# A change to a kernel

A Trainium2 kernel in Tile for eight cores. Each change is traced through the code before it is run; then its result is given, and at the end why.

## The inputs

From the reference program:

~~~python
kernel_name = 'mk_xattn_seq_d2_seqx_r2_c9be3d'
~~~

The reference program's inputs, by name, type and shape, before any split over the cores:

~~~text
x: bfloat16 [8, 100, 512]
ctx_1024: bfloat16 [8, 722, 512]
L0_xattn_wq: bfloat16 [512, 512]
L0_xattn_bq: bfloat16 [512]
L0_xattn_wk: bfloat16 [512, 512]
L0_xattn_bk: bfloat16 [512]
L0_xattn_wv: bfloat16 [512, 512]
L0_xattn_bv: bfloat16 [512]
L0_xattn_wo: bfloat16 [512, 512]
L0_xattn_bo: bfloat16 [512]
L0_xattn_ln1_g: bfloat16 [512]
L0_xattn_ln1_b: bfloat16 [512]
L0_xattn_ln2_g: bfloat16 [512]
L0_xattn_ln2_b: bfloat16 [512]
L0_xattn_w1: bfloat16 [512, 2048]
L0_xattn_b1: bfloat16 [2048]
L0_xattn_w2: bfloat16 [2048, 512]
L0_xattn_b2: bfloat16 [512]
L1_xattn_Wq: bfloat16 [512, 1024]
L1_xattn_Wk: bfloat16 [512, 1024]
L1_xattn_Wv: bfloat16 [512, 1024]
L1_xattn_Wfc: bfloat16 [1024, 512]
L1_xattn_gamma: bfloat16 [512]
L1_xattn_beta: bfloat16 [512]
~~~

## The kernel

This version passes the check below.

~~~python
from concourse import mybir
from concourse.libnrt import PhysicalAddress, get_dma_mask_from_physical, logical_to_physical_core_id
BF = mybir.dt.bfloat16
F32 = mybir.dt.float32
ACT = mybir.ActivationFunctionType
OP = mybir.AluOpType
AX = mybir.AxisListType
ENG = mybir.EngineType
SQ, SK, E = 100, 722, 512
SKP = 768
KT = 6
KN = [128] * 5 + [82]
TABLE = "natural_log_exp_and_others"
def input_shard_spec():
    b = ("core_a", "core_b", "hbm")
    return {"x": (b, None, None), "ctx_1024": (b, None, None)}
def kernel(tc, ins, outs):
    nc = tc.nc
    from contextlib import ExitStack
    from itertools import chain
    with ExitStack() as es:
        cst = es.enter_context(tc.sbuf_pool(name="cst", bufs=1))
        wk_ = es.enter_context(tc.sbuf_pool(name="work", bufs=3))
        ps1 = es.enter_context(tc.psum_pool(name="ps1", bufs=2))
        psS = es.enter_context(tc.psum_pool(name="psS", bufs=4))
        es.enter_context(tc.manual_schedule(engines={ENG.PE, ENG.Activation, ENG.DVE}))
        def T(shape, dt, name):
            return cst.tile(shape, dt, name=name)
        def P1T():
            return ps1.tile([128, 2, 512], F32, name="p1")
        def S(shape=(128, 512), dt=F32):
            return psS.tile(list(shape), dt, name="s")
        craw = T([128, KT, E], BF, "craw")
        xs = T([128, E], BF, "xs")
        ctx = ins["ctx_1024"]
        nc.sync.dma_start(out=craw[:, 0, :], in_=ctx[0, 0:128, :])
        nc.scalar.dma_start(out=craw[:, 1, :], in_=ctx[0, 128:256, :])
        nc.scalar.dma_start(out=craw[:, 2, :], in_=ctx[0, 256:384, :])
        nc.scalar.dma_start(out=craw[:, 3:5, :], in_=ctx[0, 384:640, :].rearrange("(t p) d -> p t d", p=128))
        def wtile(key, kt, n):
            return T([128, kt, n], BF, "w_" + key), ins[key][:, :].rearrange("(k p) n -> p k n", p=128)
        wk, wk_d = wtile("L0_xattn_wk", 4, 512)
        wq, wq_d = wtile("L0_xattn_wq", 4, 512)
        wv, wv_d = wtile("L0_xattn_wv", 4, 512)
        wo, wo_d = wtile("L0_xattn_wo", 4, 512)
        w1, w1_d = wtile("L0_xattn_w1", 4, 2048)
        w2, w2_d = wtile("L0_xattn_w2", 16, 512)
        Wk = [T([128, 4, 512], BF, f"Wk{i}") for i in range(2)]
        Wk_d = ins["L1_xattn_Wk"][:, :].rearrange("(k p) n -> p k n", p=128)
        Wq, Wq_d = wtile("L1_xattn_Wq", 4, 1024)
        Wv, Wv_d = wtile("L1_xattn_Wv", 4, 1024)
        Wf, Wf_d = wtile("L1_xattn_Wfc", 8, 512)
        for i in range(2):
            nc.sync.dma_start(out=Wv[:, 2 * i : 2 * i + 2, 0:512], in_=Wv_d[:, 2 * i : 2 * i + 2, 0:512])
        nc.sync.dma_start(out=craw[:82, 5, :], in_=ctx[0, 640:722, :])
        nc.sync.dma_start(out=xs[:SQ, :], in_=ins["x"][0, :, :])
        nc.sync.dma_start(out=Wk[0][:], in_=Wk_d[:, :, 0:512])
        nc.sync.dma_start(out=wk[:], in_=wk_d)
        nc.sync.dma_start(out=wq[:], in_=wq_d)
        nc.sync.dma_start(out=wv[:], in_=wv_d)
        nc.sync.dma_start(out=Wk[1][:], in_=Wk_d[:, :, 512:1024])
        nc.sync.dma_start(out=Wv[:, :, 512:1024], in_=Wv_d[:, :, 512:1024])
        nc.sync.dma_start(out=wo[:], in_=wo_d)
        nc.sync.dma_start(out=w1[:], in_=w1_d)
        nc.sync.dma_start(out=w2[:], in_=w2_d)
        nc.sync.dma_start(out=Wq[:], in_=Wq_d)
        nc.sync.dma_start(out=Wf[:], in_=Wf_d)
        prmA = T([8, 128], BF, "prmA")
        prmC = T([12, 128], BF, "prmC")
        prmB = T([24, 128], BF, "prmB")
        for i, nme in enumerate(["ln1_g", "ln1_b"]):
            nc.scalar.dma_start(out=prmA[4 * i : 4 * i + 4, :], in_=ins["L0_xattn_" + nme][:].rearrange("(a b) -> a b", b=128))
        nc.scalar.preload_act_table_set(TABLE)
        ident = T([128, 128], BF, "ident")
        nc.gpsimd.memset(ident[:], 0.0)
        nc.gpsimd.affine_select(
            out=ident[:], in_=ident[:], compare_op=OP.not_equal, fill=1.0, base=0, pattern=[[-1, 128]], channel_multiplier=1
        )
        ones = T([1, 128], BF, "ones")
        nc.gpsimd.memset(ones[:], 1.0)
        eps_t = {}
        for e in (1e-5, 1e-6):
            t = T([128, 1], F32, "eps%d" % len(eps_t))
            nc.gpsimd.memset(t[:], e)
            eps_t[e] = t
        mv = T([128, KT + 1, 2], F32, "mv")
        nc.gpsimd.memset(mv[:], 1.0)
        for i, nme in enumerate(["bk", "bq", "bv"]):
            nc.gpsimd.dma_start(out=prmC[4 * i : 4 * i + 4, :], in_=ins["L0_xattn_" + nme][:].rearrange("(a b) -> a b", b=128))
        def bload(key):
            t = T([128, E], BF, "b_" + key)
            nc.gpsimd.dma_start(out=t[:], in_=ins[key][:].partition_broadcast(128))
            return t
        for i, (nme, r0, nr) in enumerate([("ln2_g", 0, 4), ("ln2_b", 4, 4), ("b1", 8, 16)]):
            nc.gpsimd.dma_start(out=prmB[r0 : r0 + nr, :], in_=ins["L0_xattn_" + nme][:].rearrange("(a b) -> a b", b=128))
        K0T = T([128, 4, SKP], BF, "K0T")
        Q0T = T([128, 4, SQ], BF, "Q0T")
        V0 = T([128, KT, 16, 33], BF, "V0")
        K1T = T([128, 8, SKP], BF, "K1T")
        V1 = T([128, KT, 16, 65], BF, "V1")
        Q1T = T([128, 8, SQ], BF, "Q1T")
        nc.gpsimd.memset(K0T[:, :, SK:SKP], 0.0)
        nc.gpsimd.memset(K1T[:, :, SK:SKP], 0.0)
        nc.gpsimd.memset(V0[:, :, :, 32:33], 1.0)
        nc.gpsimd.memset(V1[:, :, :, 64:65], 1.0)
        sel0 = T([128, 128], BF, "sel0")
        nc.gpsimd.memset(sel0[:], 0.0)
        sel1 = T([128, 128], BF, "sel1")
        nc.gpsimd.memset(sel1[:], 0.0)
        for r in range(4):
            nc.gpsimd.memset(sel0[32 * r : 32 * r + 1, :], 1.0)
        for r in range(2):
            nc.gpsimd.memset(sel1[64 * r : 64 * r + 1, :], 1.0)
        NM = 4
        ms = []
        for i in range(NM):
            m = T([128, 128], BF, f"m{i}")
            nc.gpsimd.memset(m[:], 0.0)
            ms.append(m)
        NP = 4
        pTs = []
        for i in range(NP):
            p = T([128, 2, KT, 128], BF, f"pT{i}")
            nc.gpsimd.memset(p[:, :, :, SQ:128], 0.0)
            pTs.append(p)
        rows = T([1, 2, E], BF, "rows")
        nc.gpsimd.dma_start(out=rows[:, 0, :], in_=ins["L0_xattn_bo"][:].unsqueeze(0))
        b2B = bload("L0_xattn_b2")
        gaB = bload("L1_xattn_gamma")
        beB = bload("L1_xattn_beta")
        def rstd_of(out, var, eps):
            nc.scalar.activation(out, var, ACT.Ln, bias=eps_t[eps][: var.shape[0], :])
            nc.scalar.activation(out, out, ACT.Exp, scale=-0.5)
        every = T([128, 8, E], BF, "every")
        nc.gpsimd.memset(every[:SQ], 0.0)
        st = T([128, KT + 1, 6], F32, "st")
        rs = T([128, KT + 1, 1], F32, "rs")
        cn = T([128, KT, E], BF, "cn")
        xn = T([128, E], BF, "xn")
        cT = T([128, 4, SK], BF, "cT")
        nT = T([128, 4, SK], BF, "nT")
        def ln_stats(i, src, n):
            nc.vector.bn_stats(st[:n, i, :], src)
            nc.vector.bn_aggr(mv[:n, i, :], st[:n, i, :])
        def ln_apply(i, dst, src, n):
            nc.vector.tensor_scalar(dst, src, mv[:n, i, 0:1], rs[:n, i, :], OP.subtract, OP.mult)
        HK = [(0, 384), (384, 338)]
        def raw_tr(t):
            n = KN[t]
            ps = S((128, 4, 128), BF)
            for d in range(4):
                nc.tensor.transpose(ps[:, d, :n], craw[:n, t, d * 128 : (d + 1) * 128], ident[:n, :n])
            (nc.vector.tensor_copy if t < 2 else nc.scalar.copy)(cT[:, :, t * 128 : t * 128 + n], ps[:, :, :n])
        def ln_tr(hf, d, eng):
            k0, kw = HK[hf]
            ps = S((128, 384), BF)
            for t in range(3 * hf, 3 * hf + 3):
                n = KN[t]
                nc.tensor.transpose(
                    ps[:, t * 128 - k0 : t * 128 - k0 + n], cn[:n, t, d * 128 : (d + 1) * 128], ident[:n, :n]
                )
            if eng == 0:
                nc.vector.tensor_scalar(nT[:, d, k0 : k0 + kw], ps[:, :kw], G1[:, d : d + 1], B1[:, d : d + 1], OP.mult, OP.add)
            else:
                nc.scalar.activation(
                    nT[:, d, k0 : k0 + kw], ps[:, :kw], ACT.Identity, bias=B1[:, d : d + 1], scale=G1[:, d : d + 1]
                )
        def transp4(dst, src, scale=None, bias=None):
            ps = S((128, 4, 128), BF)
            for d in range(4):
                nc.tensor.transpose(ps[:, d, :SQ], src[:SQ, d * 128 : (d + 1) * 128], ident[:SQ, :SQ])
            if scale is None:
                nc.vector.tensor_copy(dst[:], ps[:, :, :SQ])
            else:
                for d in range(4):
                    nc.vector.tensor_scalar(
                        dst[:, d, :], ps[:, d, :SQ], scale[:, d : d + 1], bias[:, d : d + 1], OP.mult, OP.add
                    )
        def kproj(ps, j, w, src, hf):
            for d in range(4):
                yield nc.tensor.matmul(
                    ps, w[:, d, j * 128 : (j + 1) * 128], src[:, d, hf * 361 : hf * 361 + 361], start=d == 0, stop=d == 3
                )
        def vproj(ps, t, w, src, c0):
            for d in range(4):
                yield nc.tensor.matmul(
                    ps, src[:, d, t * 128 : t * 128 + KN[t]], w[:, d, c0 : c0 + 512], start=d == 0, stop=d == 3
                )
        def run(g):
            for _ in g:
                pass
        def k1_full(j):
            ps = P1T()
            for hf in range(2):
                run(kproj(ps[:, hf, :361], j % 4, Wk[j // 4], cT, hf))
            nc.scalar.copy(K1T[:, j, 0:SK].rearrange("p (h k) -> p h k", h=2), ps[:, :, :361])
        def bank(wide):
            if wide is None:
                return S()
            return P1T()[:, 0, :] if wide is True else wide
        def k1_half(j, hf, wide=None):
            ps = bank(wide)
            yield from kproj(ps[:, :361], j % 4, Wk[j // 4], cT, hf)
            nc.scalar.copy(K1T[:, j, hf * 361 : hf * 361 + 361], ps[:, :361])
        def k0_half(j, hf, wide=None):
            ps = bank(wide)
            yield from kproj(ps[:, :361], j, wk, nT, hf)
            nc.scalar.activation(K0T[:, j, hf * 361 : hf * 361 + 361], ps[:, :361], ACT.Identity, bias=BK[:, j : j + 1])
        def v1_half(t, hf, wide=None):
            n = KN[t]
            ps = bank(wide)
            yield from vproj(ps[:n, :], t, Wv, cT, hf * 512)
            nc.scalar.copy(V1[:n, t, hf * 8 : hf * 8 + 8, 0:64], ps[:n, :].rearrange("p (h e) -> p h e", e=64))
        def v0_one(t, _, wide=None):
            n = KN[t]
            ps = bank(wide)
            yield from vproj(ps[:n, :], t, wv, nT, 0)
            nc.scalar.copy(V0[:n, t, :, 0:32], ps[:n, :].rearrange("p (h e) -> p h e", e=32))
        def q_proj(dst, w, src, g, bias):
            ps = S((128, 4, 128), F32)
            for j in range(4):
                for d in range(4):
                    nc.tensor.matmul(
                        ps[:, j, :SQ], w[:, d, (g + j) * 128 : (g + j + 1) * 128], src[:, d, :], start=d == 0, stop=d == 3
                    )
            if bias is None:
                nc.vector.tensor_copy(dst[:, g : g + 4, :], ps[:, :, :SQ])
            else:
                nc.vector.tensor_tensor(
                    dst[:, g : g + 4, :], ps[:, :, :SQ], bias.unsqueeze(2).to_broadcast([128, 4, SQ]), OP.add
                )
        fill = []
        def unit(wide=None):
            f, a, b = fill.pop(0)
            return f(a, b, wide)
        def filler(k=1):
            for _ in range(k):
                if fill:
                    run(unit())
        warm = T([128, 512], BF, "warm")
        nc.vector.memset(warm[:], 0.0)
        wps = S()
        for i in range(5):
            nc.tensor.matmul(wps[:], warm[:, 0:128], warm[:])
        raw_tr(0)
        raw_tr(1)
        for t in range(5):
            ln_stats(t, craw[:, t, :], 128)
        run(v1_half(0, 0))
        raw_tr(2)
        run(v1_half(1, 0))
        raw_tr(3)
        raw_tr(4)
        run(v1_half(2, 0))
        raw_tr(5)
        rstd_of(rs[:, 0:3, 0], mv[:, 0:3, 1], 1e-5)
        run(v1_half(3, 0))
        ln_stats(5, craw[:82, 5, :], 82)
        ln_stats(6, xs[:SQ, :], SQ)
        for t in range(3):
            ln_apply(t, cn[:, t, :], craw[:, t, :], 128)
        pA_ps = S((128, 8), BF)
        nc.tensor.transpose(pA_ps[:, :8], prmA[:8, :], ident[:8, :8])
        PA = T([128, 8], F32, "PA")
        nc.vector.tensor_copy(PA[:], pA_ps[:, :8])
        G1, B1 = PA[:, 0:4], PA[:, 4:8]
        rstd_of(rs[:, 3:7, 0], mv[:, 3:7, 1], 1e-5)
        for t in range(3, 6):
            ln_apply(t, cn[: KN[t], t, :], craw[: KN[t], t, :], KN[t])
        ln_apply(6, xn[:SQ, :], xs[:SQ, :], SQ)
        run(v1_half(4, 0))
        for d in range(4):
            ln_tr(0, d, d % 2)
        run(v1_half(5, 0))
        k1_full(0)
        for d in range(4):
            ln_tr(1, d, d % 2)
        pC_ps = S((128, 12), BF)
        nc.tensor.transpose(pC_ps[:, :12], prmC[:12, :], ident[:12, :12])
        PC = T([128, 12], F32, "PC")
        nc.vector.tensor_copy(PC[:], pC_ps[:, :12])
        BK, BQ, BV = [PC[:, 4 * i : 4 * i + 4] for i in range(3)]
        xnT = T([128, 4, SQ], BF, "xnT")
        transp4(xnT, xn, G1, B1)
        k1_full(1)
        run(k0_half(0, 0))
        run(k0_half(0, 1))
        q_proj(Q0T, wq, xnT, 0, BQ)
        run(k1_half(2, 0))
        OT0 = T([128, 4, SQ], BF, "OT0")
        class Attn:
            def __init__(self, L):
                self.L = L
                self.QT, self.KT_, self.V, self.OT = (Q0T, K0T, V0, OT0) if L == 0 else (Q1T, K1T, V1, None)
                self.dh = 32 if L == 0 else 64
                self.R = 4 if L == 0 else 2
                self.sel = sel0 if L == 0 else sel1
                self.scale = 1.0 / 32**0.5 if L == 0 else 1.0 / 8.0
                self.copy = nc.scalar.copy if L else nc.vector.tensor_copy
                self.mT = {}
                self.oq = None
                self.ready = None
                self.OTs = {}
                self.done = []
                self.n = 0
            def loc(self, p, k):
                h = 2 * p + k
                return h // self.R, (h % self.R) * self.dh
            def p1(self, p, k):
                j, a = self.loc(p, k)
                m = ms[p % NM]
                tl = P1T()
                for hf in range(2):
                    yield nc.tensor.matmul(
                        tl[:SQ, hf, :361],
                        self.QT[a : a + self.dh, j, :],
                        self.KT_[a : a + self.dh, j, hf * 361 : hf * 361 + 361],
                    )
                nc.vector.tensor_reduce(m[:SQ, a : a + 1], tl[:SQ, :, :361], AX.XY, OP.max, negate=True)
            def mt(self, p, ps):
                m = ms[p % NM]
                nc.tensor.transpose(ps[:, :SQ], m[:SQ, :], ident[:SQ, :SQ])
                mT = wk_.tile([128, SQ], BF, name="mT")
                self.copy(mT[:], ps[:, :SQ])
                self.mT[p] = mT
            def mtfin(self, p):
                ps = S((128, 3, 128), BF)
                mo = cst.tile([128, 3, SQ], BF, name=f"mo{self.n}")
                self.n += 1
                lo = hi = 1
                if p is not None:
                    nc.tensor.transpose(ps[:, 0, :SQ], ms[p % NM][:SQ, :], ident[:SQ, :SQ])
                    self.mT[p] = mo[:, 0, :]
                    lo = 0
                for j, oq in self.done:
                    nc.tensor.transpose(ps[:, hi, :SQ], oq[:SQ].rearrange("p h e -> p (h e)"), ident[:SQ, :SQ])
                    self.OTs[j] = mo[:, hi, :]
                    hi += 1
                self.done = []
                nc.scalar.copy(mo[:, lo:hi, :], ps[:, lo:hi, :SQ])
            def p2(self, p, k, h, s=None):
                j, a = self.loc(p, k)
                dh = self.dh
                if s is None:
                    s = S()
                for i in range(3):
                    kt = 3 * h + i
                    yield nc.tensor.matmul(
                        s[:, i * SQ : (i + 1) * SQ],
                        self.KT_[a : a + dh, j, kt * 128 : kt * 128 + 128],
                        self.QT[a : a + dh, j, :],
                        start=i == 0,
                        stop=False,
                    )
                yield nc.tensor.matmul(
                    s[:, : 3 * SQ],
                    self.sel[a : a + dh, :],
                    self.mT[p][a : a + dh, :].unsqueeze(1).to_broadcast([dh, 3, SQ]),
                    start=False,
                    stop=True,
                )
                nc.scalar.activation(
                    pTs[p % NP][:, k, 3 * h : 3 * h + 3, :SQ],
                    s[:, : 3 * SQ].rearrange("p (k q) -> p k q", q=SQ),
                    ACT.Exp,
                    scale=self.scale,
                )
            def av(self, p):
                dh = self.dh
                w = dh + 1
                o = S((128, 2, w))
                for k in (1, 0):
                    h = 2 * p + k
                    for kt in range(KT):
                        n = KN[kt]
                        nc.tensor.matmul(
                            o[:, k, :], pTs[p % NP][:n, k, kt, :], self.V[:n, kt, h, :], start=kt == 0, stop=kt == KT - 1
                        )
                pg = 1 if self.L else 2
                if p % pg == 0:
                    self.oq = wk_.tile([128, 2 * pg, dh], BF, name=f"oq{self.L}")
                c = 2 * (p % pg)
                ri = wk_.tile([128, 2], F32, name="ri")
                nc.vector.reciprocal(ri[:SQ, :], o[:SQ, :, dh])
                if self.L:
                    for k in (1, 0):
                        nc.scalar.mul(self.oq[:SQ, k, :], o[:SQ, k, 0:dh], ri[:SQ, k : k + 1])
                else:
                    nc.vector.tensor_tensor(
                        self.oq[:SQ, c : c + 2, :],
                        o[:SQ, :, 0:dh],
                        ri[:SQ, :].unsqueeze(2).to_broadcast([SQ, 2, dh]),
                        OP.mult,
                    )
                if p % pg == pg - 1:
                    self.ready = (p // pg, self.oq)
                    self.done.append(self.ready)
            def fin(self, ready=None, ps=None):
                if ready is None:
                    ready, self.ready = self.ready, None
                if ready is None:
                    return
                j, oq = ready
                if ps is None:
                    ps = S((128, 128), BF)
                nc.tensor.transpose(ps[:, :SQ], oq[:SQ].rearrange("p h e -> p (h e)"), ident[:SQ, :SQ])
                nc.vector.tensor_scalar(self.OT[:, j, :], ps[:, :SQ], BV[:, j : j + 1], None, OP.add)
        def inter(*gens):
            gens = [g for g in gens if g is not None]
            while gens:
                for g in list(gens):
                    try:
                        next(g)
                    except StopIteration:
                        gens.remove(g)
        fill += [(k0_half, 1, 0), (k0_half, 1, 1)] + [(v0_one, t, 0) for t in range(KT)]
        fill += [(k0_half, j, hf) for j in (2, 3) for hf in range(2)]
        fill += [(k1_half, 2, 1)] + [(k1_half, j, hf) for j in range(3, 8) for hf in range(2)]
        fill += [(v1_half, t, 1) for t in range(KT)]
        A = Attn(0)
        for b in range(9):
            has1, c, d = b < 8, b - 1, b - 2
            has2 = 0 <= c < 8
            inter(
                A.p1(b, 0) if has1 else None,
                A.p1(b, 1) if has1 else None,
                chain(A.p2(c, 0, 0), A.p2(c, 0, 1)) if has2 else None,
                chain(A.p2(c, 1, 0), A.p2(c, 1, 1)) if has2 else None,
            )
            done = A.ready
            A.ready = None
            if d >= 0:
                A.av(d)
            psf = S((128, 128), BF) if done else None
            psm = S((128, 128), BF) if has1 else None
            if b < 2:
                filler(2)
            run(unit(True))
            if has1:
                u = unit()
                next(u)
                next(u)
                A.mt(b, psm)
                run(u)
            if done:
                A.fin(done, psf)
        A.av(7)
        psx = P1T()
        psx = psx[:, 0, :]
        nc.tensor.matmul(psx[:SQ, :], ident[:SQ, :SQ], xs[:SQ, :], start=True, stop=False)
        nc.tensor.matmul(psx[:SQ, :], ones[0:1, :SQ], rows[0:1, 0, :], start=False, stop=False)
        for j in range(3):
            nc.tensor.matmul(psx[:SQ, :], OT0[:, j, :], wo[:, j, :], start=False, stop=False)
        A.fin()
        filler(1)
        nc.tensor.matmul(psx[:SQ, :], OT0[:, 3, :], wo[:, 3, :], start=False, stop=True)
        PB = T([128, 24], F32, "PB")
        st2 = T([128, 6], F32, "st2")
        mv2 = T([128, 2], F32, "mv2")
        rs2 = T([128, 1], F32, "rs2")
        yn = T([128, E], BF, "yn")
        nc.vector.bn_stats(st2[:SQ, :], psx[:SQ, :])
        nc.vector.bn_aggr(mv2[:SQ, :], st2[:SQ, :])
        rstd_of(rs2[:SQ, :], mv2[:SQ, 1:2], 1e-5)
        pB_ps = S((128, 24), BF)
        nc.tensor.transpose(pB_ps[:, :24], prmB[:24, :], ident[:24, :24])
        nc.vector.tensor_copy(PB[:], pB_ps[:, :24])
        filler(3)
        G2, B2, BH = PB[:, 0:4], PB[:, 4:8], PB[:, 8:24]
        nc.vector.tensor_scalar(yn[:SQ, :], psx[:SQ, :], mv2[:SQ, 0:1], rs2[:SQ, :], OP.subtract, OP.mult)
        ynT = T([128, 4, SQ], BF, "ynT")
        nc.scalar.preload_act_table(ACT.Gelu)
        transp4(ynT, yn, G2, B2)
        filler(1)
        x1b = T([128, E], F32, "x1b")
        nc.vector.tensor_tensor(x1b[:SQ, :], psx[:SQ, :], b2B[:SQ, :], OP.add)
        hT = T([128, 16, SQ], BF, "hT")
        for g in range(4):
            ps = S((128, 4, 128))
            for j in range(4):
                i = 4 * g + j
                for d in range(4):
                    nc.tensor.matmul(
                        ps[:, j, :SQ], w1[:, d, i * 128 : (i + 1) * 128], ynT[:, d, :], start=d == 0, stop=d == 3
                    )
            for j in range(4):
                i = 4 * g + j
                nc.scalar.activation(hT[:, i, :], ps[:, j, :SQ], ACT.Gelu, bias=BH[:, i : i + 1])
        ps = S()
        for i in range(16):
            nc.tensor.matmul(ps[:SQ, :], hT[:, i, :], w2[:, i, :], start=i == 0, stop=i == 15)
        nc.scalar.preload_act_table_set(TABLE)
        x2 = T([128, E], F32, "x2")
        x2h = T([128, E], BF, "x2h")
        x2l = T([128, E], BF, "x2l")
        nc.vector.tensor_tensor(x2h[:SQ, :], ps[:SQ, :], x1b[:SQ, :], OP.add)
        x2T = T([128, 4, SQ], BF, "x2T")
        filler(1)
        transp4(x2T, x2h)
        filler(1)
        nc.vector.tensor_tensor(x2[:SQ, :], ps[:SQ, :], x1b[:SQ, :], OP.add)
        nc.gpsimd.tensor_tensor(x2l[:SQ, :], x2[:SQ, :], x2h[:SQ, :], OP.subtract)
        q_proj(Q1T, Wq, x2T, 0, None)
        q_proj(Q1T, Wq, x2T, 4, None)
        A = Attn(1)
        inter(A.p1(0, 0))
        inter(A.p1(0, 1))
        for b in range(8):
            if b > 0:
                inter(A.p1(b, 1), A.p2(b - 2, 0, 1) if b >= 2 else None)
                A.mtfin(b - 1)
            if b >= 3:
                A.av(b - 3)
            if b < 7:
                inter(A.p1(b + 1, 0), A.p2(b - 1, 1, 0) if b >= 1 else None)
                if b == 0:
                    filler(1)
                if b >= 1:
                    inter(A.p2(b - 1, 0, 0), A.p2(b - 1, 1, 1))
            else:
                inter(A.p2(b - 1, 0, 0), A.p2(b - 1, 1, 0))
                inter(A.p2(b - 1, 0, 1), A.p2(b - 1, 1, 1))
        psz = P1T()
        psz = psz[:, 0, :]
        def fc(j):
            nc.tensor.matmul(psz[:SQ, :], A.OTs[j], Wf[:, j, :], start=False, stop=j == 7)
        A.av(5)
        nc.tensor.matmul(psz[:SQ, :], ident[:SQ, :SQ], x2h[:SQ, :], start=True, stop=False)
        nc.tensor.matmul(psz[:SQ, :], ident[:SQ, :SQ], x2l[:SQ, :], start=False, stop=False)
        A.mtfin(7)
        for j in range(3):
            fc(j)
        inter(A.p2(7, 0, 0), A.p2(7, 1, 0))
        inter(A.p2(7, 0, 1), A.p2(7, 1, 1))
        A.av(6)
        for j in range(3, 6):
            fc(j)
        A.mtfin(None)
        A.av(7)
        fc(6)
        A.mtfin(None)
        fc(7)
        st3 = T([128, 6], F32, "st3")
        mv3 = T([128, 2], F32, "mv3")
        rs3 = T([128, 1], F32, "rs3")
        nc.vector.bn_stats(st3[:SQ, :], psz[:SQ, :])
        nc.vector.bn_aggr(mv3[:SQ, :], st3[:SQ, :])
        rstd_of(rs3[:SQ, :], mv3[:SQ, 1:2], 1e-6)
        zn = T([128, E], F32, "zn")
        nc.vector.scalar_tensor_tensor(zn[:SQ, :], psz[:SQ, :], mv3[:SQ, 0:1], gaB[:SQ, :], OP.subtract, OP.mult)
        mine = T([128, E], BF, "mine")
        nc.vector.scalar_tensor_tensor(mine[:SQ, :], zn[:SQ, :], rs3[:SQ, :], beB[:SQ, :], OP.mult, OP.add)
        with tc.collective(replica_groups=[list(range(8))], shared_outs=[every[:SQ]], sems=1) as cc:
            (recv,) = cc.sems
            for arm in tc.SwitchCoreId([ENG.Pool]):
                rank = arm.logical % 8
                root = logical_to_physical_core_id(arm.logical - rank, arm.node_id_4, trn_type="TRN2")
                if rank:
                    to = PhysicalAddress.from_phys(root)
                    cc.remote_dma(
                        every[:SQ, rank, :],
                        mine[:SQ, :],
                        remote_sem=recv,
                        pid=to.pnc,
                        routing_id=to.rid,
                        dma_engine_mask=get_dma_mask_from_physical(arm.pa.phys, root),
                    )
                else:
                    cc.wait_entry_barrier(synchronizes=[every[:SQ]])
                    inc = 0
                    for r in range(1, 8):
                        src = logical_to_physical_core_id(arm.logical + r, arm.node_id_4, trn_type="TRN2")
                        inc += bin(get_dma_mask_from_physical(src, root)).count("1")
                    cc.wait_inc(recv, inc, acquire=[every[:SQ]])
        out = outs[0]
        nc.scalar.dma_start(out=out[0, :, :], in_=mine[:SQ, :])
        nc.sync.dma_start(out=out[1:8, :, :].rearrange("r p f -> p r f"), in_=every[:SQ, 1:8, :])
~~~

## The check

Each version is built for the chip and then run in the instruction-level simulator with its race detector on. The run must end, and the outputs must be finite and agree with the reference within bounds. A version can fail by a data race, a semaphore race, a deadlock, NaN or inf, wrong values, a read of memory that it has not written, or a refusal by the build. The simulator fills memory that was never written with NaN and refuses most reads of bytes that still belong to an earlier tile. Tile gives a tile its slot at its first write; tiles of one tag take their slots in the order in which the code first writes them, while other ready work may be reordered; a deadlock over slots is found when the kernel is built.

## Change 1, to the kernel above

~~~diff
--- before.py
+++ after.py
@@ -17,7 +17,6 @@
 def kernel(tc, ins, outs):
     nc = tc.nc
     from contextlib import ExitStack
-    from itertools import chain
     with ExitStack() as es:
         cst = es.enter_context(tc.sbuf_pool(name="cst", bufs=1))
         wk_ = es.enter_context(tc.sbuf_pool(name="work", bufs=3))
@@ -320,6 +319,7 @@
             def mt(self, p, ps):
                 m = ms[p % NM]
                 nc.tensor.transpose(ps[:, :SQ], m[:SQ, :], ident[:SQ, :SQ])
+            def mt_copy(self, p, ps):
                 mT = wk_.tile([128, SQ], BF, name="mT")
                 self.copy(mT[:], ps[:, :SQ])
                 self.mT[p] = mT
@@ -365,6 +365,47 @@
                     ACT.Exp,
                     scale=self.scale,
                 )
+            def p2pair(self, p):
+                dh = self.dh
+                bk = [S(), S(), S()]
+                def head(k):
+                    j, a = self.loc(p, k)
+                    def qk(out, kt, start):
+                        return nc.tensor.matmul(
+                            out,
+                            self.KT_[a : a + dh, j, kt * 128 : kt * 128 + 128],
+                            self.QT[a : a + dh, j, :],
+                            start=start,
+                            stop=False,
+                        )
+                    def less(out, n, stop=True):
+                        mT = self.mT[p][a : a + dh, :]
+                        return nc.tensor.matmul(
+                            out,
+                            self.sel[a : a + dh, :],
+                            mT.unsqueeze(1).to_broadcast([dh, n, SQ]) if n > 1 else mT,
+                            start=False,
+                            stop=stop,
+                        )
+                    for i in range(5):
+                        yield qk(bk[k][:, i * SQ : (i + 1) * SQ], i, i == 0)
+                    yield less(bk[k][:, : 5 * SQ], 5)
+                    nc.scalar.activation(
+                        pTs[p % NP][:, k, 0:5, :SQ],
+                        bk[k][:, : 5 * SQ].rearrange("p (k q) -> p k q", q=SQ),
+                        ACT.Exp,
+                        scale=self.scale,
+                    )
+                    yield qk(bk[2][:, k * SQ : (k + 1) * SQ], 5, k == 0)
+                    yield less(bk[2][:, k * SQ : (k + 1) * SQ], 1, k == 1)
+                    if k == 1:
+                        nc.scalar.activation(
+                            pTs[p % NP][:, :, 5, :SQ],
+                            bk[2][:, : 2 * SQ].rearrange("p (k q) -> p k q", q=SQ),
+                            ACT.Exp,
+                            scale=self.scale,
+                        )
+                return [head(0), head(1)]
             def av(self, p):
                 dh = self.dh
                 w = dh + 1
@@ -395,16 +436,16 @@
                 if p % pg == pg - 1:
                     self.ready = (p // pg, self.oq)
                     self.done.append(self.ready)
-            def fin(self, ready=None, ps=None):
-                if ready is None:
-                    ready, self.ready = self.ready, None
-                if ready is None:
-                    return
-                j, oq = ready
-                if ps is None:
-                    ps = S((128, 128), BF)
-                nc.tensor.transpose(ps[:, :SQ], oq[:SQ].rearrange("p h e -> p (h e)"), ident[:SQ, :SQ])
+            def fin_tr(self, ready, ps):
+                nc.tensor.transpose(ps[:, :SQ], ready[1][:SQ].rearrange("p h e -> p (h e)"), ident[:SQ, :SQ])
+            def fin_copy(self, ready, ps):
+                j = ready[0]
                 nc.vector.tensor_scalar(self.OT[:, j, :], ps[:, :SQ], BV[:, j : j + 1], None, OP.add)
+            def fin(self):
+                ready, self.ready = self.ready, None
+                ps = S((128, 128), BF)
+                self.fin_tr(ready, ps)
+                self.fin_copy(ready, ps)
         def inter(*gens):
             gens = [g for g in gens if g is not None]
             while gens:
@@ -424,26 +465,28 @@
             inter(
                 A.p1(b, 0) if has1 else None,
                 A.p1(b, 1) if has1 else None,
-                chain(A.p2(c, 0, 0), A.p2(c, 0, 1)) if has2 else None,
-                chain(A.p2(c, 1, 0), A.p2(c, 1, 1)) if has2 else None,
+                *(A.p2pair(c) if has2 else ()),
             )
             done = A.ready
             A.ready = None
             if d >= 0:
                 A.av(d)
-            psf = S((128, 128), BF) if done else None
-            psm = S((128, 128), BF) if has1 else None
             if b < 2:
                 filler(2)
-            run(unit(True))
+            run(unit())
+            u = unit(True)
+            next(u)
+            next(u)
+            ps = S((128, 2, 128), BF)
             if has1:
-                u = unit()
-                next(u)
-                next(u)
-                A.mt(b, psm)
-                run(u)
+                A.mt(b, ps[:, 0, :])
             if done:
-                A.fin(done, psf)
+                A.fin_tr(done, ps[:, 1, :])
+            if has1:
+                A.mt_copy(b, ps[:, 0, :])
+            if done:
+                A.fin_copy(done, ps[:, 1, :])
+            run(u)
         A.av(7)
         psx = P1T()
         psx = psx[:, 0, :]
~~~

### Trace

1. The diff, in order:
 - The `chain` import goes.
 - `mt` keeps only the PE transpose. `mt_copy` takes the `mT` allocation and the copy.
 - New `p2pair(p)`: three tag-`s` PSUM tiles, `bk[0]`, `bk[1]` and `bk[2]`. Five key tiles per head go into the head's own bank (columns 0:500), and the sixth of both heads into `bk[2]` (0:100 and 100:200). Three Exp activations write `pTs`.
 - `fin` splits into `fin_tr`, `fin_copy` and a short `fin`.
 - The layer 0 loop uses `*A.p2pair(c)`, swaps the normal and wide fill units, and puts both transposes into one tile `ps` of [128,2,128] BF.

2. Names. Is `chain` still used? Its only use was the replaced pair of lines. Is `mt` called in layer 1? That layer uses `mtfin`, and `p2` stays for it. `self.mT[p]` is read inside `less`, which runs lazily in block b = p+1, after `mt_copy(p)` in block p. `fin()` after the loop needs `ready`: `A.av(7)` sets it, because 7 % 2 == 1. These close.

3. Fill units. The list holds 2+6+4+1+10+6 = 29. Old use in the loop: 4 each for b=0,1, 2 each for b=2..7, 1 for b=8, so 21. New: b=8 takes 2, so 22. Later calls ask for 1+3+1+1+1+1 = 8, and `filler` skips an empty list, so all 29 run and the last call does nothing. Blocks 0 and 1 run 8 units: `k0_half` for j=1 and all six `v0_one`, before `av(0)` at b=2. `k0_half` for j=2 goes at b=2, before `p1(4)`; j=3 goes at b=3, before `p1(6)`. No read comes before its write.

4. Does `ps` always get a first write? At b=0..7 `has1` is true. At b=8 `done` holds the pair from `av(5)` (set at b=7), so `fin_tr` writes `ps[:,1,:]`. Each half is read only where it was written. Transposes of 2-byte elements write aligned pairs: 100 columns is even, and the halves start at bytes 0 and 256. The second transpose clears bank bits but no data, and nothing accumulates there. Both copies are on DVE (`self.copy` is `vector.tensor_copy` for L=0). Closed.

5. Slots. `ps1` takes 2 x 2 banks and `psS` takes 4, which makes all 8. Block b first writes bk0, bk1, bk2 (for b≥1), o (for b≥2), a unit tile (three for b<2) and `ps`. The unit tile may have to wait for a slot that a bk activation frees; those activations precede it in ACT order, and their matmuls precede it on PE. For the wide unit, the `p1` tiles are freed by DVE reductions already issued. The wide unit's remaining two matmuls follow the transposes and wait on neither copy. No cycle appears.

6. Bank size and operands. `bk[k][:, :5*SQ]` is 500 fp32 = 2000 bytes ≤ 2048. Moving size is 500 ≤ 512. `mT` with n=1 is [32,100], matching the output's 100 columns. Key tile 5 reads K0T columns 640:768, whose tail 722:768 was memset. `pTs[..., :, 5, :SQ]` is [128,2,100], and its input view is [128,2,100]. `av` reads kt 0..5, all written.

7. Written bits in `bk[2]`. `inter` steps head 0 and then head 1 in each round. Round 7: head 0 issues `qk(bk[2][:, 0:100], 5, True)`, head 1 issues `qk(bk[2][:, 100:200], 5, False)`. The first clears the bank and sets columns 0:100; the second finds clear bits and overwrites. Round 8: `less` on 0:100 adds, then `less` on 100:200 adds. The sums are right by the flags. Head 0's last matmul has stop=False, and the Trainium skill (PSUM) says the last flag has no effect. The arithmetic closes.

8. Which rows of the array do those writes use? `loc` with R=4 and dh=32 gives p=0: head 0 a=0, head 1 a=32. p=1: a=64 and 96. p=6: a=0 and 32. p=7: a=64 and 96. The operands are `KT_[a:a+32, ...]` and `QT[a:a+32, ...]`, so K=32 and the row tile follows the start partition. The two heads of every pair are in different row tiles. Output partitions are 0:128 for both, so all four quadrants are shared.

9. Are they ordered by more than the queue? On PE, round 7 is head 0 row tile a into `bk[2]`, directly followed by head 1 row tile a+32 into `bk[2]`; round 8 repeats this. In block b=1 `p1` has ended after its two rounds, so nothing stands between them. No engine is in between, no data passes from one write to the other, and the columns are disjoint. The Trainium skill (PSUM) states that different row tiles cannot access one bank at the same time and that software must synchronise them; two such writes into one bank × quadrant raise the collision error from 4 columns up. Its TensorE page says matmuls in distinct row groups run concurrently, a few nanoseconds apart. Starting and completing in program order therefore does not separate them. Tile's bank tracking leaves two TensorE instructions with queue order only, which is declared insufficient across row tiles.

10. Did the earlier code have the same exposure? Old `p2` used one `s` tile per call, each call for a single head, and `p1` one `tl` per head, so each bank saw one row tile. `psx` mixes K=100, K=1 at partition 0 and K=128, all including row group 0, so those are not disjoint row tiles. `bk[0]` and `bk[1]` each stay within one head. Only `bk[2]` is new in this respect.

11. Weighing. Names, fill order, slots, bits and shapes all close. The shared bank `bk[2]` has two unsynchronised TensorE writers from disjoint row tiles in each of the eight pairs, first at b=1, on every schedule because the PE order is fixed. The forecast is a PSUM bank conflict reported by the race detector. The remaining doubt is whether the simulator models PE against PE across row tiles; otherwise the values look correct.

Verdict before the run: it fails with a data race (chance of passing: 17 in 100).

### Result

The version failed with a data race.

~~~text
concourse.bass_interp.WorkerRaceCondition: Worker process crashed during simulation: 1 (exit code 1), 2 (exit code 1), 3 (exit code 1), 4 (exit code 1), 5 (exit code 1), 6 (exit code 1), 7 (exit code 1), 8 (exit code 1)
Worker 1 raised bass_rust.PsumBankConflict: PSUM bank conflict (core 0): PE WRITE(s_475) and the earlier PE WRITE(s_475) both use PSUM bank 5, partitions 0-31, and nothing orders them: the earlier instruction is PE instruction #330 and engine PE is only synchronized with PE instructions through #296. PSUM collision: two Tensor Engine matmuls from different row tiles (stationary operands at SBUF partitions 0 and 32, tiling mode 32x128) write the same PSUM bank quadrant (partitions 0-127 and 0-127) without ordering. The PE array runs different row tiles of one tiling mode concurrently; on trn2 t [cut]
Prior Instruction I-497 :  PE Matmult out=[dt.float32@s_475_set:[[512, 128], [1, 100]]] in=[dt.bfloat16@Q0T_166_set:[[400, 32], [1, 100]], dt.bfloat16@K0T_165_set+640:[[3072, 32], [1, 128]]] start_tensor_calc=True stop_tensor_calc=False tile_size=(32, 128) tile_position=(0, 0) ldweights=False  layer=timed_kernel
Current Instruction I-499 :  PE Matmult out=[dt.float32@s_475_set+100:[[512, 128], [1, 100]]] in=[dt.bfloat16@Q0T_166_set+12800:[[400, 32], [1, 100]], dt.bfloat16@K0T_165_set+98944:[[3072, 32], [1, 128]]] start_tensor_calc=False stop_tensor_calc=False tile_size=(32, 128) tile_position=(32, 0) ldweights=False  layer=timed_kernel
Prior Instruction Traceback:
File "kernel.py", line 465, in kernel
inter(
File "kernel.py", line 454, in inter
next(g)
File "kernel.py", line 399, in head
yield qk(bk[2][:, k * SQ : (k + 1) * SQ], 5, k == 0)
File "kernel.py", line 374, in qk
return nc.tensor.matmul
~~~

## Trying a fix

Steps 7 to 9 found it: s_475 is `bk[2]`. Matmuls I-497 and I-499, at SBUF partitions 0 and 32, share bank 5 without ordering. A repair must give each head its own bank; a two-bank `P1T()` keeps the joint Exp.

~~~diff
--- before.py
+++ after.py
@@ -368,5 +368,5 @@
             def p2pair(self, p):
                 dh = self.dh
-                bk = [S(), S(), S()]
+                bk = [S(), S(), P1T()]
                 def head(k):
                     j, a = self.loc(p, k)
@@ -397,10 +397,10 @@
                         scale=self.scale,
                     )
-                    yield qk(bk[2][:, k * SQ : (k + 1) * SQ], 5, k == 0)
-                    yield less(bk[2][:, k * SQ : (k + 1) * SQ], 1, k == 1)
+                    yield qk(bk[2][:, k, :SQ], 5, True)
+                    yield less(bk[2][:, k, :SQ], 1)
                     if k == 1:
                         nc.scalar.activation(
                             pTs[p % NP][:, :, 5, :SQ],
-                            bk[2][:, : 2 * SQ].rearrange("p (k q) -> p k q", q=SQ),
+                            bk[2][:, :, :SQ],
                             ACT.Exp,
                             scale=self.scale,
~~~

Each bank of the new tile sees one row tile, and each head clears and accumulates in its own bank. The pools stay at eight banks. A block now first writes up to four `p1` tiles over two slots: two scores, `bk[2]`, the wide unit. Their readers are reductions, Exp and a copy already issued ahead of the reuse, so no cycle appears. A race elsewhere that the first one hid is the remaining doubt. Chance of passing: 88 in 100.

The patched version passed the check.

The run confirms that the patch cures the fault, though the patched version was not run on a chip: the two heads write different banks, and the joint Exp with its three activations per pair stays. It gives up some slack in `ps1`: in blocks 1 to 7 four `p1` tiles share two slots where three did, so `bk[2]` also waits for a score reduction. The try says that a repair must give each head its own bank, which is too strong: a wait that holds one row tile's matmuls until the other's have completed would also meet the rule.

## Why change 1 failed

The deciding rule is on the Trainium skill's PSUM page: different row tiles of one tiling mode may not write one bank × quadrant unsynchronised, and disjoint columns do not help. Before the change, each `p2` call took its own `s = S()` for a single head.

A chip would be harmed too. The PSUM page gives error 1004 at 4 or more fp32 columns per matmul, and these write 100. This kernel on a chip: not run.

The trace in hindsight. The forecast was right. Steps 8 and 9 decided it: step 8 derived a=0 and a=32 for p=0, and step 9 found only queue order between the two writes. The result settles the doubt in step 11 whether the simulator models two row tiles on PE. It also shows that the build found no deadlock over slots, as step 5 expected. The sums that step 7 worked out for a shared `bk[2]` were never compared with the reference: the failing run ended before that, and in the patched version each head has its own bank and its own start flag. The fill order, the shapes and the two transposes in one `ps` are unchanged there, and passed with it.

To carry over. When a change lets matmuls from different row tiles of one tiling mode, such as the K=32 heads here or K=64 heads, write the same PSUM bank and quadrant, check whether anything beyond PE queue order separates them; disjoint columns and correct start flags are not enough.
